# A change to a kernel

A Trainium2 kernel in raw Bass. Each change is traced through the code before it is run; then its result is given, and at the end why.

## The inputs

From the reference program:

~~~python
kernel_name = 'mk_gnn_preln_d4_gnn_r32_9c6296'
~~~

The reference program's inputs, by name, type and shape:

~~~text
x: float32 [3125, 128]
src: int32 [50000]
dst: int32 [50000]
edge_attr_16: float32 [50000, 16]
edge_attr_4: float32 [50000, 4]
edge_attr_8: float32 [50000, 8]
node_type_4: int32 [3125]
L1_gnn_W1: float32 [160, 128]
L1_gnn_b1: float32 [128]
L1_gnn_W2: float32 [128, 128]
L1_gnn_b2: float32 [128]
L2_gnn_W_l: float32 [128, 128]
L2_gnn_b_l: float32 [128]
L2_gnn_W_r: float32 [128, 128]
L2_gnn_b_r: float32 [128]
L2_gnn_att: float32 [4, 32]
L2_gnn_bias: float32 [128]
L3_gnn_W_up_s: float32 [32, 32]
L3_gnn_W_up_v: float32 [32, 32]
L3_gnn_W_r1: float32 [8, 8]
L3_gnn_W_r2: float32 [8, 128]
L3_gnn_W_dn_s: float32 [64, 64]
L3_gnn_W_dn_v: float32 [64, 32]
L3_gnn_W_sk_s: float32 [4, 32, 64]
L3_gnn_W_sk_v: float32 [4, 32, 32]
~~~

## The kernel

This version passes the check below. Parts that the changes do not touch are left out, as marked.

~~~python
from contextlib import ExitStack
import concourse.bass as bass
from concourse import mybir
F32 = mybir.dt.float32
BF16 = mybir.dt.bfloat16
I32 = mybir.dt.int32
ALU = mybir.AluOpType
ACT = mybir.ActivationFunctionType
AX = mybir.AxisListType.X
P = 128
NODES, D = 3125, 128
EDGES = 50000
NBLK = -(-NODES // P)
NPAD = NBLK * P
NT = -(-EDGES // P)
NV = NT + NBLK - 1
VB = 5
NB = NV // VB
DEPTH = 3
# ... lines 20 to 23 left out
VG = -(-NV // P)
VW = VG * P
WG = [min(P, NV - g * P) for g in range(VG)]
HEADS, C = 4, 32
N_ATTR = 16 + 4 + 8
LAYERS = 3
SPECIES = 4
CH = 6
ROWS = 18 + 4 + 8
SH, RAD = 18, 22
# ... lines 34 to 36 left out
MSG = 256
SUM_SCALE = 16.0 ** -0.5 * 8.0 ** -0.5 * 64.0 ** -0.5 * 32.0 ** 0.5
OUTW = 160
# ... lines 40 to 44 left out
SUBW = 16
# ... lines 46 to 49 left out
KEYS = NBLK * SUBW
BANKS = 8
HOTS = 2 * VB
# ... lines 53 to 59 stand in the diff
SPLIT = ((0, 2), (2, 11), (11, 35), (35, 59), (59, NB))
DSLOT = 64
assert CB * CHUNKS == NBLK
assert NB * VB == NV and (NB - PEEL) % DEPTH == 0 and 24 <= SLOT and AB * VB == NVA
def gnn_program(nc, x, edge_ids, last_dst, edge_attrs, species, w1a, w1b, b1, w2, row_params, wlr, wup,
                wr1, wr2, wdn_a, wdn_b, wsk, out):
    ctx = ExitStack()
    with ctx:
        def sb(name, shape, dt=F32):
            return ctx.enter_context(nc.sbuf_tensor(name, shape, dt))
        def sem(name):
            return ctx.enter_context(nc.semaphore(name))
        def dram(name, shape, dt=F32):
            return nc.dram_tensor(name, shape, dt).ap()
        tables = [dram(f"table{i}", [NPAD, D]) for i in range(2)]
        adjacency = dram("adjacency", [NBLK, P, ABLK])
# ... lines 76 to 81 stand in the diff
        HB = sb("HB", [P, NBLK * HW])
        H = HB[:, 0:NBLK * D].rearrange("p (b d) -> p b d", b=NBLK)
        HT_AT = NV * 8 + NPAD + 136
        RX = sb("RX", [P, HT_AT + 2 * NV * HEADS + 80])
# ... lines 86 to 92 stand in the diff
        invalid_neg = sb("invalid_neg", [P, VG, P])
        begins = sb("begins", [P, 4 * NT + 600])
        src_idx = sb("src_idx", [P, NV + 1], I32)
# ... lines 96 to 100 left out
        iota = sb("iota", [P, P])
        iota_h = sb("iota_h", [P, KEYS + P], mybir.dt.int16)
        zeros_b = sb("zeros_b", [P, KEYS], BF16)
        stv = sb("stv", [P, 6, 4])
        stvi = sb("stvi", [P, 2, 4], I32)
        small = sb("small", [P, 8, NBLK])
# ... lines 107 to 111 left out
        means = sb("means", [P, NBLK, 32])
        tv = sb("tv", [P, 6, VG])
        tvi = sb("tvi", [P, VG], I32)
        vrow = sb("vrow", [4, P], I32)
        rowi = begins[0:1, 0:2 * NT + 600].bitcast(I32)
# ... lines 117 to 123 left out
        wr1_s = sb("wr1_s", [P, P])
        wr2_s = sb("wr2_s", [8 * VB, VB, P])
        wdna_s, wdnb_s = sb("wdna_s", [P, 96]), sb("wdnb_s", [P, 64])
        PS = ctx.enter_context(nc.psum_tensor("PS", [P, 8, 512], F32))
        PSF = PS[:, :, :].rearrange("p a b -> p (a b)")
        def view(t, offset, dims, parts=P, dt=None):
            t, at = t if isinstance(t, tuple) else (t, 0)
            width = 1
            for n in t.shape[1:]:
                width *= n
            return bass.AP(t, offset + at, [[width, parts]] + [list(d) for d in dims])
# ... lines 135 to 138 left out
        H_OF = [H0, H1, H]
# ... lines 140 to 162 left out
        BATCH_OF = []
# ... lines 164 to 169 left out
        PM = view(RX, 0, [[8, NV], [1, 8]])
# ... lines 171 to 175 left out
        MS_AT = NV * HEADS
        MS = view(HT, MS_AT, [[HEADS, NV], [1, HEADS]])
        hid = view(RX, 0, [[1, NPAD]])
        bias2 = rows_s[:, 0:D]
        att = rows_s[:, D:2 * D]
        gat_bias = rows_s[:, 2 * D:3 * D]
# ... lines 182 to 190 stand in the diff
            n = sum(on_dve(i) == on_dve(f) for i in range(f + 1))
# ... lines 192 to 219 stand in the diff
        NEAR_AT = 5888
        assert RADIAL_AT + RG * P <= 7680 and NEAR_AT + DEPTH * VB * P // 2 <= SH * (NV + 1)
        def score_rows(i):
            return view(G, i * VB * D, [[D, VB], [1, D]]) if i < DEPTH else view(SCR, ROWS_AT + (i - DEPTH) * VB * D, [[D, VB], [1, D]])
        def near(i):
            return view(AT, NEAR_AT + i * VB * P // 2, [[1, VB * P // 2]]).bitcast(mybir.dt.int16)
        radial = view(SCR, RADIAL_AT, [[P, RG], [1, P]])
        END_AT = 2 * NV * HEADS
        PARTS = 3 * 8
        PART_AT = 0
# ... lines 230 to 236 stand in the diff
        def OHW(p):
            return view(SCR, OHW_AT + p * VB * P // 2, [[1, VB * P // 2]]).bitcast(BF16).rearrange("p (v n) -> p v n", v=VB)
# ... lines 239 to 249 left out
        def bc(ap_tensor, offset, dims, parts=P):
            return view(ap_tensor, offset, dims, parts)
        S = {}
        def s(name):
            if name not in S:
                S[name] = sem(name)
            return S[name]
# ... lines 257 to 273 left out
        def load_all(eng):
# ... lines 275 to 277 left out
            eng.dma_start(rows_s[:], row_params.partition_broadcast(P)).then_inc(s("weights_loaded"), 16)
# ... lines 279 to 284 left out
        def _(sp):
            sp.dma_start(rowi[:, 0:NT], last_dst).then_inc(s("last_loaded"), 16)
            sp.wait_ge(s("x_tail_zeroed"), 1)
# ... lines 288 to 300 stand in the diff
                sp.wait_ge(s("evacuated"), BANKS + PER_BLK * (b + 1))
# ... lines 302 to 311 stand in the diff
                    sp.wait_ge(s("table_ready"), CHUNKS * i + c + 1)
                    sp.dma_start(tables[i][c * CB * P:(c + 1) * CB * P, :].rearrange("(b p) d -> p b d", p=P),
                                 src[:, c * CB:(c + 1) * CB]).then_inc(s("table_written"), 16)
                if i == 0:
                    sp.wait_ge(s("attrs_summed"), NB)
# ... lines 317 to 338 stand in the diff
                    for k in range(NB):
# ... lines 340 to 346 stand in the diff
                            sp.wait_ge(s("conv_weights_made"), k - DEPTH + 1)
                        sp.dma_start(bc(SCR, CH_AT + p * P, [[1, P]], 8 * VB),
                                     radial_hidden[bass.ds(k * 8 * VB, 8 * VB), :]).then_inc(s(f"hidden_back{p}"), 16)
# ... lines 350 to 358 left out
        def _(pool):
            pool.memset(X[:, NBLK - 1, :], 0.0).then_inc(s("x_tail_zeroed"), 1)
            pool.iota(iota_i[:], pattern=[[1, P]], base=0, channel_multiplier=0).then_inc(s("iota_made"), 1)
            pool.iota(tvi[:], pattern=[[P, VG]], base=0, channel_multiplier=1).then_inc(s("iota_made"), 1)
# ... lines 363 to 372 stand in the diff
            pool.wait_ge(s("pairs_found"), 1)
            for g in range(4):
                for j in range(TPS):
                    at = bass.IndirectOffsetOnAxis(ap=stvi[:, j, g:g + 1], axis=0)
                    pool.indirect_dma_start(sup_ids(g)[:, j], None, edge_ids, at).then_inc(s("pair_ids_in"), 16)
            pool.wait_ge(s("tiles_found"), 1)
            for g in range(VG):
                at = bass.IndirectOffsetOnAxis(ap=tvi[:, g:g + 1], axis=0)
                pool.indirect_dma_start(id_rows(g), None, edge_ids, at).then_inc(s("ids_in"), 16)
# ... lines 382 to 388 stand in the diff
                pool.wait_ge(s("maxima_placed"), 1)
                for k0, k1 in SPLIT:
                    v0, n = VB * k0, VB * (k1 - k0)
                    pm = view(RX, 8 * v0, [[8, n], [1, 8]])
                    left = view(SCR, LEFT8_AT, [[8, n], [1, 8]])
                    part = lambda j: parts(v0, n)[:, :, 8 * j:8 * j + 8]
# ... lines 395 to 401 left out
            def done(ins):
# ... lines 403 to 416 stand in the diff
                                            bass.IndirectOffsetOnAxis(ap=src_idx[:, v:v + 1], axis=0)).then_inc(s(f"score_gathered{i}"), 16)
            pool.wait_ge(s("species_loaded"), 32)
            pool.tensor_copy(view(AT, SPECIES_AT, [[1, NPAD]]), view(AT, SPECIES_AT, [[1, NPAD]]).bitcast(I32)).then_inc(s("species_ready"), 1)
# ... lines 420 to 435 left out
        def _(act):
            load_all(act)
            def norm_part(n):
                to = H_OF[0][:, :, 0:D] if n == 0 else H
# ... lines 440 to 446 left out
            def copy_idx(name, k, p, m):
# ... lines 448 to 450 left out
                act.copy(gather_idx[:, p, :], src_idx[:, bass.ds(VB * k, VB)]).then_inc(s(f"{name}_idx_ready"), 1)
# ... lines 452 to 456 left out
            for f in range(N_FILL):
                if f == ACT_FILLS:
                    norm_part(0)
                if not on_dve(f):
# ... lines 461 to 467 stand in the diff
                b = u // PER_BLK
                if u % PER_BLK == 0 and b >= RING:
                    act.wait_ge(s(f"block_moved{b % RING}"), 16 * (b // RING))
                act.copy(adj(b % RING)[:, :, u % PER_BLK * SUBW:(u % PER_BLK + 1) * SUBW],
                         PS[:, u % BANKS, 0:KEYS].rearrange("p (s d) -> p s d", d=SUBW)).then_inc(s("evacuated"), 1)
# ... lines 473 to 487 left out
            for k in range(NB):
# ... lines 489 to 491 left out
                if 1 <= k <= RG // 2:
                    act.wait_ge(s("hidden_pre_made"), k)
                    act.activation(view(SCR, RADIAL_AT + (k - 1) * 256, [[1, 256]]), PS[:, 7, 256:512], ACT.Silu,
                                   scale=8.0 ** -0.5).then_inc(s("radial_hidden_ready"), 1)
# ... lines 496 to 512 left out
            def weights_and_hot(k, p):
                act.wait_ge(s("conv_weights_made"), k + 1)
                act.copy(bc(SCR, W_AT + p * VB * P, [[1, VB * P]]), bc(PS, 5 * 512, [[1, VB * P]])).then_inc(s("conv_weights"), 1)
                if late(k, DEPTH):
# ... lines 517 to 523 stand in the diff
                act.activation(oh, oh, ACT.Relu, bias=1.0, scale=-1.0).then_inc(s("conv_hot"), 1)
            batches(act, conv)
            weights_and_hot(NB - 1, LAST[0])
# ... lines 527 to 540 left out
        def _(dve):
            steps = [0]
            def done(ins):
                steps[0] += 1
                ins.then_inc(s("dve_step"), 1)
                dve.wait_ge(s("dve_step"), steps[0])
            def mark(ins):
                steps[0] += 1
                ins.then_inc(s("dve_step"), 1)
                return steps[0]
            def norm(n):
                to = H_OF[0][:, :, 0:D] if n == 0 else H
# ... lines 553 to 603 left out
            dve.tensor_scalar(stv[:, 1, 0:2], stv[:, 1, 0:2], float(NVA), None, ALU.min).then_inc(s("pair_blocks_ready"), 1)
# ... lines 605 to 609 left out
            dve.tensor_copy(tvi[:], tv[:, 2, :]).then_inc(s("tiles_found"), 1)
            done(dve.tensor_tensor(tv[:, 3, :], tv[:, 0, :], tv[:, 2, :], ALU.subtract))
            done(dve.tensor_scalar(tv[:, 4, :], tv[:, 3, :], float(NBLK - 1), None, ALU.min))
# ... lines 613 to 619 stand in the diff
                done(dve.tensor_scalar(rowi[:, 0:NB], view(begins, B0 + q, [[VB, NB]], 1).bitcast(I32), 5 * q, None, ALU.logical_shift_left))
                done(dve.tensor_tensor(block_words[:], block_words[:], rowi[:, 0:NB], ALU.bitwise_or))
# ... lines 622 to 627 left out
            for r in range(2):
                words = bank_words[:, r * AB:(r + 1) * AB]
                for q in range(VB):
                    to = some if q else words
# ... lines 632 to 637 left out
            for g in range(4):
# ... lines 639 to 653 left out
                done(dve.memset(small[:, 7, :], 0.0))
            for g in range(VG):
                dve.wait_ge(s("ids_in"), 16 * VG)
# ... lines 657 to 681 stand in the diff
                    dve.wait_ge(s("fill_turned"), f + 1)
                    dst, src = fill_copy(f)
# ... lines 684 to 693 stand in the diff
                dve.wait_ge(s(f"radial_rows_stored{i}"), 32)
# ... lines 695 to 702 left out
            done(dve.memset(H0[:, :, D:HW], 1.0))
# ... lines 704 to 735 stand in the diff
                dve.wait_ge(s("block_summed"), n + 1)
# ... lines 737 to 741 left out
                dve.scalar_tensor_tensor(new, ps[:, 0:D], inv_deg[:, 1, b:b + 1], H_OF[i][:, b, 0:D], ALU.mult, ALU.add).then_inc(s("block_updated"), 1)
# ... lines 743 to 745 left out
            for n in range(LAYERS * NBLK):
# ... lines 747 to 760 stand in the diff
            dve.tensor_tensor(means[:, :, 16:32], means[:, :, 16:32], view(inv_deg, NBLK, [[1, NBLK], [0, 16]]), ALU.mult).then_inc(s("means_ready"), 1)
# ... lines 762 to 764 left out
            row = lambda i: rows_s[:, i * D:(i + 1) * D]
# ... lines 766 to 782 left out
            for g in range(7):
# ... lines 784 to 787 left out
                if (4 * g + w) // CB > 4 * g // CB:
                    dve.wait_ge(s("xl_copied"), g + 1)
                    dve.memset(small[:, 6, :], 0.0).then_inc(s("table_ready"), 1)
# ... lines 791 to 793 left out
            done(dve.scalar_tensor_tensor(H[:], H[:], 0.2, H[:], ALU.mult, ALU.max))
            done(dve.tensor_tensor(H[:], H[:], view(rows_s, D, [[0, NBLK], [1, D]]), ALU.mult))
# ... lines 796 to 802 stand in the diff
            def begin(g):
# ... lines 804 to 841 left out
            dve.wait_ge(s("scored"), NB)
            dve.wait_ge(s("own_copied"), NB)
            flat = lambda t, at, step=1: view(t, at + (N16 - 1 if step < 0 else 0), [[step, N16]])
            dve.wait_ge(s("scores_turned"), 1)
            for g in range(VG):
                w = WG[g]
                ins = dve.tensor_tensor(view(HB, g * HEADS * P, [[P, HEADS], [1, P]], w), view(PS, g * 512, [[P, HEADS], [1, P]], w),
                                        view(invalid_neg, g * P, [[0, HEADS], [1, P]], w), ALU.add)
# ... lines 850 to 856 stand in the diff
                dve.tensor_copy(view(HT, END_AT + (0 * VG + g) * 4, [[1, 4]]), view(SCR, PRE_AT + g * 512 + P - 1, [[P, 4]]))
                dve.tensor_copy(view(HT, END_AT + (1 * VG + g) * 4, [[1, 4]]), view(SCR, SUF_AT + g * 512, [[P, 4]]))
# ... lines 859 to 895 left out
            dve.memset(small[:, 6, :], 0.0).then_inc(s("maxima_ready"), 1)
            dve.wait_ge(s("maxima_turned"), 1)
            for g in range(VG):
                w = WG[g]
                ms = view(HT, MS_AT + g * P * HEADS, [[1, HEADS], [HEADS, w]])
                ins = dve.tensor_tensor(ms, ms, view(PS, g * 512, [[P, HEADS], [1, w]]), ALU.max)
# ... lines 902 to 916 stand in the diff
            dve.wait_ge(s("sum_done"), NB)
# ... lines 918 to 924 left out
            dve.tensor_tensor(self_prob[:], self_score[:], node_max[:], ALU.subtract).then_inc(s("self_below_max"), 1)
# ... lines 926 to 965 left out
            def where_to_add(k):
                word = dve.value_load(block_words[0:1, bass.ds(k, 1)])
                at = [dve.snap(((word >> (5 * q)) & 31) * MSG, min_val=0, max_val=(NBLK - 1) * MSG) for q in range(VB)]
# ... lines 969 to 978 left out
            def message(k, p, m):
# ... lines 980 to 983 left out
                at, adds = (ahead.pop() if ahead else where_to_add(k - 1)) if late(k, 1) else (None, None)
# ... lines 985 to 1013 left out
            for b in range(NBLK):
# ... lines 1015 to 1021 left out
                if b in (HALVES[0][1] + 2, NBLK - 1):
                    half = int(b == NBLK - 1)
                    b0, b1 = HALVES[half]
                    at = lambda c, dims: view(SCR, b0 * OUTW + c, [[OUTW, b1 - b0]] + dims)
# ... lines 1026 to 1031 left out
                    dve.tensor_tensor(xv, xv, at(64, [[1, 32], [32, 3]]), ALU.add).then_inc(s("result_ready"), 1)
        @block.tensor
        def _(pe):
            def turn_h(n):
                for b in range(NBLK):
# ... lines 1037 to 1039 left out
                        elif b == 4 * ACT_GROUPS:
                            pe.wait_ge(s("normed_dve"), n + 2)
# ... lines 1042 to 1048 stand in the diff
            pe.matmul(PS[:, 0, 0:NT], ones_row[:], rowf[:, 0:NT], start=True, stop=True).then_inc(s("ends_spread"), 1)
            pe.wait_ge(s("pair_blocks_ready"), 1)
# ... lines 1051 to 1065 left out
            for f in range(N_FILL):
                g, j = FILLS[f]
                if 2 <= f < 6:
# ... lines 1069 to 1089 stand in the diff
                pe.wait_ge(s("evacuated"), room)
                for q in range(VB):
# ... lines 1092 to 1098 left out
                    pe.matmul(PSF[:, bass.ds(bank, KEYS)], src_hot(v, 1), key_hot(v, 1), start=False, stop=False,
                              skip_group_check=True).then_inc(s("visit_built"), 1)
            def attr_sums(k):
# ... lines 1102 to 1112 stand in the diff
            pe.wait_ge(s("sage_ready"), 1)
            for n, (i, b, slot, fetch) in enumerate(STEPS):
# ... lines 1115 to 1234 left out
            def sums(k, p):
# ... lines 1236 to 1268 left out
def kernel(x, src, dst, edge_attr_16, edge_attr_4, edge_attr_8, node_type_4, L1_gnn_W1, L1_gnn_b1, L1_gnn_W2, L1_gnn_b2,
# ... lines 1270 to 1279 left out
    attrs = np.zeros((NT * P, N_ATTR), f32)
# ... lines 1281 to 1317 left out
~~~

## The check

Each version is built for the chip and then run in the instruction-level simulator with its race detector on. The run must end, and the outputs must be finite and agree with the reference within bounds. A version can fail by a data race, a semaphore race, a deadlock, NaN or inf, wrong values, a read of memory that it has not written, or a refusal by the build. The simulator fills memory that was never written with NaN and refuses most reads of bytes that still belong to an earlier tile.

## Change 1, to the kernel above

~~~diff
--- before.py
+++ after.py
@@ -53,7 +53,9 @@
 RING = 3
 ABLK = NBLK * P
 HW = D + 4
-SA = 17
+TABLES = VB
+TWIN_W = 51
+SENT_W = 49
 VPG = P // 8
 RG = -(-NV // VPG)
 ROWS_RING = 5
@@ -76,6 +78,8 @@
         gathered_rows = dram("gathered_rows", [NB, P, VB * D])
         radial_rows = dram("radial_rows", [VG * P, 8 * P])
         radial_hidden = dram("radial_hidden", [VPG * RG * 8, P])
+        sender_of_visit = dram("sender_of_visit", [VG * P * P], mybir.dt.int16)
+        sent_sums = [dram(f"sent_sums{q}", [NPAD + P, SENT_W]) for q in range(TABLES)]
         dst_in_block = dram("dst_in_block", [VG * P * P], mybir.dt.int16)
         block_of_visit = dram("block_of_visit", [VG, P], I32)
         X = sb("X", [P, NBLK, D])
@@ -86,7 +90,7 @@
         HT = (RX, HT_AT)
         SCR = sb("SCR", [P, 7680])
         AT = sb("AT", [P, ROWS, NV + 1])
-        EI = sb("EI", [P, 5, VW])
+        EI = sb("EI", [P, 4, VW])
         G = sb("G", [P, DEPTH, VB, D])
         OH = sb("OH", [P, DEPTH, VB, P])
         dst_rows = sb("dst_rows", [P, VG, 3, P])
@@ -182,9 +186,9 @@
         attr_rows = view(SCR, 0, [[N_ATTR * P, 2], [1, N_ATTR * P]])
         def id_rows(g):
             return view(HT, g * 3 * P, [[1, 3 * P]]).bitcast(I32)
-        FILLS = [(g, j) for g in range(VG) for j in range(2)] + [(g, j) for g in range(VG) for j in range(2, 9)]
+        FILLS = [(g, 0) for g in range(VG)] + [(g, j) for g in range(VG) for j in range(1, 6)]
         N_FILL = len(FILLS)
-        ACT_FILLS = 18
+        ACT_FILLS = 12
         def on_dve(f):
             return f >= ACT_FILLS and f % 2 == 0
         def copies(f):
@@ -192,28 +196,44 @@
             return s("fill_copied_dve" if on_dve(f) else "fill_copied_act"), n
         def fill_copy(f):
             g, j = FILLS[f]
-            n = 1 if j == 1 else 4
-            if j < 2:
+            n = 4
+            if j == 0:
                 w = P
-                dst = view(EI, 4 * j * VW + g * P, [[VW, n], [1, w]])
+                dst = view(EI, g * P, [[VW, n], [1, w]])
             else:
                 w = min(P, NV + 1 - g * P)
-                row = (0, 4, 8, 12, SH, RAD, RAD + 4)[j - 2]
+                row = (0, 4, 8, 12, SH)[j - 1]
                 dst = view(AT, row * (NV + 1) + g * P, [[NV + 1, n], [1, w]])
             return dst, view(PS, (2 + f % 6) * 512, [[P, n], [1, w]])
-        def OHS(p):
-            return view(OH, p * VB * P, [[P, VB], [1, P]])
-        def products(p):
-            return view(SCR, p * VB * NBLK * SA, [[NBLK * SA, VB], [SA, NBLK], [1, SA]])
         OHD_AT = 0
-        PARTS3_AT = OHD_AT + 2 * VB * P // 2
-        SBH_AT = PARTS3_AT + 2 * VB * 24
-        LEFT_AT = SBH_AT + 2 * VB * NBLK
-        assert LEFT_AT + 2 * VB * 16 <= DEPTH * VB * D
+        EQ_AT = DEPTH * VB * P // 2
+        TWINS_AT = EQ_AT + 2 * VB * P // 2
+        LEFT_AT = TWINS_AT + 2 * VB * 26
+        FLAG_AT = LEFT_AT + 2 * VB * 16
+        assert FLAG_AT + 3 * VB <= 4 * NT + 600
+        SUMS_AT = RAD * (NV + 1)
+        SENT_AT = SUMS_AT + DEPTH * VB * TWIN_W
+        SHIFT_AT = SENT_AT + DEPTH * VB
+        LIMIT_AT = SHIFT_AT + NV + 1
+        assert LIMIT_AT + 16 <= ROWS * (NV + 1) and VB * TWIN_W <= 512
+        ZERO_AT = RAD * (NV + 1)
+        def sender(i):
+            return view(begins, i * VB * P // 2, [[1, VB * P // 2]]).bitcast(mybir.dt.int16)
+        def twin_hot(p):
+            return view(begins, EQ_AT + p * VB * P // 2, [[1, VB * P // 2]]).bitcast(BF16).rearrange("p (v n) -> p v n", v=VB)
+        def twin_sums(i):
+            return view(AT, SUMS_AT + i * VB * TWIN_W, [[TWIN_W, VB], [1, TWIN_W]])
+        sent_to = [view(AT, SENT_AT + i * VB, [[1, VB]]).bitcast(I32) for i in range(DEPTH)]
+        key_shift = view(AT, SHIFT_AT, [[1, NV]])
+        limits = view(AT, LIMIT_AT, [[0, VB], [1, 2]])
+        marks = view(AT, LIMIT_AT + 2, [[0, VB], [1, 3]])
+        dummy = view(AT, LIMIT_AT + 5, [[1, 1]])
         def OHD(p):
             return view(G, OHD_AT + p * VB * P // 2, [[1, VB * P // 2]]).bitcast(BF16).rearrange("p (v n) -> p v n", v=VB)
         def attr_parts(p):
-            return view(G, PARTS3_AT + p * VB * 24, [[1, VB * 24]]).bitcast(BF16).rearrange("p (v n) -> p v n", v=VB)
+            return view(begins, TWINS_AT + p * VB * 26, [[1, VB * 26]]).bitcast(BF16).rearrange("p (v n) -> p v n", v=VB)
+        def sent(q):
+            return view(RX, q * NBLK * SENT_W, [[1, NBLK * SENT_W]])
         Z_AT = 0
         ROWS_AT = 2 * VB * D
         RADIAL_AT = ROWS_AT + (ROWS_RING - DEPTH) * VB * D
@@ -230,7 +250,7 @@
         LEFT8_AT = PART_AT + NV * PARTS // 2
         OHW_AT = LEFT8_AT + 8 * VB * max(b - a for a, b in SPLIT)
         SUM8_AT = OHW_AT + DEPTH * VB * P // 2
-        BACK = 5
+        BACK = ROWS_RING
         assert SUM8_AT + 8 * NBLK <= 7680
         def parts(v, n):
             return view(SCR, PART_AT, [[1, NV * PARTS // 2]]).bitcast(BF16)[:, v * PARTS:(v + n) * PARTS].rearrange("p (v n) -> p v n", v=n)
@@ -288,13 +308,14 @@
             sp.dma_start(X[:, 0:NBLK - 1, :], x[0:(NBLK - 1) * P, :].rearrange("(b p) d -> p b d", p=P)).then_inc(s("x_loaded"), 16)
             sp.dma_start(X[0:NODES - (NBLK - 1) * P, NBLK - 1, :], x[(NBLK - 1) * P:NODES, :]).then_inc(s("x_loaded"), 16)
             sp.wait_ge(s("blocks_turned"), 1)
-            sp.dma_start(block_of_visit, vrow[:, 0:P]).then_inc(s("blocks_out"), 16)
-            sp.wait_ge(s("blocks_out"), 16)
-            sp.dma_start(rowi[:, 2 * NT:2 * NT + VW], block_of_visit.rearrange("g v -> (g v)").rearrange("(o n) -> o n", o=1)).then_inc(s("blocks_in"), 16)
+            sp.dma_start(block_of_visit, vrow[:, 0:P]).then_inc(s("blocks_moved"), 16)
+            sp.wait_ge(s("blocks_moved"), 16)
+            sp.dma_start(rowi[:, 2 * NT:2 * NT + VW], block_of_visit.rearrange("g v -> (g v)").rearrange("(o n) -> o n", o=1)).then_inc(s("blocks_moved"), 16)
             for g in range(VG):
                 sp.wait_ge(s("kinds_ready"), g + 1)
-                sp.dma_start(dst_in_block[g * P * P:(g + 1) * P * P].rearrange("(p n) -> p n", p=P),
-                             view(RX, 20 * P + g * P // 2, [[1, P // 2]]).bitcast(mybir.dt.int16)).then_inc(s("near_stored"), 16)
+                for to, at in ((dst_in_block, 20 * P), (sender_of_visit, 22 * P)):
+                    sp.dma_start(to[g * P * P:(g + 1) * P * P].rearrange("(p n) -> p n", p=P),
+                                 view(RX, at + g * P // 2, [[1, P // 2]]).bitcast(mybir.dt.int16)).then_inc(s("rows16_stored"), 16)
                 sp.wait_ge(s(f"attrs_in{g % 2}"), 16 * (g // 2 + 1))
                 sp.dma_start(radial_rows[g * P:(g + 1) * P, :], view(SCR, (g % 2) * N_ATTR * P + 20 * P, [[1, 8 * P]])).then_inc(s(f"radial_rows_stored{g % 2}"), 16)
             for b in range(NBLK):
@@ -302,10 +323,21 @@
                 sp.dma_start(adjacency[b], view(RX, b % RING * ABLK, [[1, ABLK]])).then_inc(s(f"block_moved{b % RING}"), 16)
             for r in range(RING):
                 sp.wait_ge(s(f"block_moved{r}"), 16 * len(range(r, NBLK, RING)))
+            for q in range(TABLES):
+                sp.dma_start(sent_sums[q].rearrange("(p n) d -> p (n d)", p=P), view(AT, ZERO_AT, [[1, (NBLK + 1) * SENT_W]])).then_inc(s("sent_cleared"), 16)
+            sp.wait_ge(s("rows16_stored"), 32 * VG)
             for n, (i, b, slot, fetch) in enumerate(STEPS):
+                for k in BATCH_OF[n]:
+                    if k >= DEPTH:
+                        sp.wait_ge(s("attrs_hot"), k - DEPTH + 1)
+                    sp.dma_start(sender(k % DEPTH), sender_of_visit[k * VB * P:(k + 1) * VB * P].partition_broadcast(P)).then_inc(s(f"row16_in{k % DEPTH}"), 16)
                 if fetch:
                     sp.wait_ge(s("block_summed"), n - RING + 1)
                     sp.dma_start(view(RX, slot * ABLK, [[1, ABLK]]), adjacency[b]).then_inc(s(f"block_moved{slot}"), 16)
+            sp.wait_ge(s("block_summed"), LAYERS * NBLK)
+            for q in range(TABLES):
+                sp.wait_ge(s(f"scattered{q}"), 16 * NB)
+                sp.dma_start(sent(q), sent_sums[q][0:NPAD, :].rearrange("(p n) d -> p (n d)", p=P)).then_inc(s("sent_in"), 16)
             for i in range(2):
                 src = XL
                 for c in range(CHUNKS):
@@ -317,22 +349,22 @@
                     sp.dma_start(view(AT, SPECIES_AT, [[1, NPAD]]).bitcast(I32), species.partition_broadcast(P)).then_inc(s("species_loaded"), 16)
                     sp.dma_start(view(AT, SKIP_AT, [[1, SPECIES * OUTW]]), wsk).then_inc(s("species_loaded"), 16)
                     sp.dma_start(radial, radial_rows.rearrange("v (a e) -> (v a) e", e=P)[0:RG * P, :].rearrange("(g p) e -> p g e", p=P)).then_inc(s("radial_loaded"), 16)
-                    sp.wait_ge(s("radial_zeroed"), 1)
+                    sp.wait_ge(s("ones_made"), 4)
                     for j in range(VPG):
                         sp.dma_start(wr1_s[8 * j:8 * j + 8, 8 * j:8 * j + 8], wr1.rearrange("(a q) c -> a q c", q=VB)[:, 0, 0:8]).then_inc(s("radial_loaded"), 16)
                     for k in range(NB + DEPTH):
                         if k < NB:
                             if k >= DEPTH:
                                 sp.wait_ge(s("z_hot"), k - DEPTH + 1)
-                            sp.dma_start(near(k % DEPTH), dst_in_block[k * VB * P:(k + 1) * VB * P].partition_broadcast(P)).then_inc(s(f"near_in{k % DEPTH}"), 16)
+                            sp.dma_start(near(k % DEPTH), dst_in_block[k * VB * P:(k + 1) * VB * P].partition_broadcast(P)).then_inc(s(f"row16_in{k % DEPTH}"), 16)
                         if k >= DEPTH:
                             i, m = (k - DEPTH) % ROWS_RING, (k - DEPTH) // ROWS_RING
                             sp.wait_ge(s(f"score_gathered{i}"), 16 * VB * (m + 1))
-                            sp.dma_start(gathered_rows[k - DEPTH], score_rows(i).rearrange("p a b -> p (a b)")).then_inc(s(f"rows_stored{i}"), 16)
+                            sp.dma_start(gathered_rows[k - DEPTH], score_rows(i).rearrange("p a b -> p (a b)")).then_inc(s(f"rows_moved{i}"), 16)
                     sp.wait_ge(s("radial_hidden_ready"), RG // 2)
                     sp.dma_start(radial_hidden.rearrange("(g p) e -> p g e", p=P), radial).then_inc(s("hidden_stored"), 16)
                     for i in range(ROWS_RING):
-                        sp.wait_ge(s(f"rows_stored{i}"), 16 * len(range(i, NB, ROWS_RING)))
+                        sp.wait_ge(s(f"rows_moved{i}"), 16 * len(range(i, NB, ROWS_RING)))
                     sp.wait_ge(s("hidden_stored"), 16)
                     sp.wait_ge(s("probs_ready"), 1)
                     sp.wait_ge(s("maxima_placed"), 1)
@@ -340,7 +372,7 @@
                         if k >= BACK:
                             sp.wait_ge(s("sum_hot"), k - BACK + 1)
                         sp.dma_start(view(HT, k % BACK * VB * D, [[1, VB * D]]),
-                                     gathered_rows[k]).then_inc(s(f"rows_back{k % BACK}"), 16)
+                                     gathered_rows[k]).then_inc(s(f"rows_moved{k % BACK}"), 16)
                 if i == 1:
                     def load_hidden(k, p, m):
                         if late(k, DEPTH):
@@ -363,10 +395,11 @@
             pool.iota(rowi[:, NT:2 * NT], pattern=[[1, NT]], base=0, channel_multiplier=0).then_inc(s("iota_made"), 1)
             pool.memset(ident[:], 0.0).then_inc(s("ident_zeroed"), 1)
             pool.memset(ones_row[:], 1.0).then_inc(s("ones_made"), 1)
-            pool.memset(AT[:, 16:18, :], 1.0).then_inc(s("ones_made"), 1)
-            pool.iota(iota_h[:, 0:KEYS], pattern=[[1, KEYS]], base=1, channel_multiplier=0).then_inc(s("key_iota_made"), 1)
-            pool.iota(iota_h[:, KEYS:KEYS + P], pattern=[[1, P]], base=0, channel_multiplier=0).then_inc(s("key_iota_made"), 1)
-            pool.memset(zeros_b[:], 0.0).then_inc(s("zeros_made"), 1)
+            pool.iota(iota_h[:, 0:KEYS], pattern=[[1, KEYS]], base=1, channel_multiplier=0).then_inc(s("iota_made"), 1)
+            pool.iota(iota_h[:, KEYS:KEYS + P], pattern=[[1, P]], base=0, channel_multiplier=0).then_inc(s("iota_made"), 1)
+            pool.memset(zeros_b[:], 0.0).then_inc(s("ones_made"), 1)
+            pool.memset(view(AT, ZERO_AT, [[1, (NBLK + 1) * SENT_W]]), 0.0).then_inc(s("ones_made"), 1)
+            pool.memset(wr1_s[:], 0.0).then_inc(s("ones_made"), 1)
             pool.wait_ge(s("ident_zeroed"), 1)
             pool.affine_select(out=ident[:], in_=ident[:], compare_op=ALU.not_equal, fill=1.0, base=0,
                                pattern=[[-1, P]], channel_multiplier=1).then_inc(s("ident_made"), 1)
@@ -382,7 +415,7 @@
             for g in range(VG):
                 at = bass.IndirectOffsetOnAxis(ap=tvi[:, g:g + 1], axis=0)
                 if g >= 2:
-                    pool.wait_ge(s("fill_turned"), 2 * VG + 7 * (g - 1))
+                    pool.wait_ge(s("fill_turned"), VG + 5 * (g - 1))
                     pool.wait_ge(s(f"radial_rows_stored{g % 2}"), 16 * (g // 2))
                 pool.indirect_dma_start(view(SCR, (g % 2) * N_ATTR * P, [[1, N_ATTR * P]]), None, edge_attrs, at).then_inc(s(f"attrs_in{g % 2}"), 16)
             def split_all():
@@ -403,14 +436,21 @@
                 steps[0] += 1
                 ins.then_inc(s("split_step"), 1)
                 pool.wait_ge(s("split_step"), steps[0])
-            pool.memset(wr1_s[:], 0.0).then_inc(s("radial_zeroed"), 1)
+            pool.wait_ge(s("sent_cleared"), 16 * TABLES)
+            for k in range(NB):
+                pool.wait_ge(s("sent_placed"), k + 1)
+                for q in range(VB):
+                    if k >= 1:
+                        pool.wait_ge(s(f"scattered{q}"), 16 * k)
+                    pool.indirect_dma_start(sent_sums[q], bass.IndirectOffsetOnAxis(ap=sent_to[k % DEPTH][:, q:q + 1], axis=0),
+                                            twin_sums(k % DEPTH)[:, q, 0:SENT_W], None, compute_op=ALU.add).then_inc(s(f"scattered{q}"), 16)
             pool.wait_ge(s("idx_made"), 1)
             pool.wait_ge(s("table_written"), written(1))
             for k in range(NB):
                 i, m = k % ROWS_RING, k // ROWS_RING
                 if k >= ROWS_RING:
                     pool.wait_ge(s("z_read"), k - ROWS_RING + 1)
-                    pool.wait_ge(s(f"rows_stored{i}"), 16 * m)
+                    pool.wait_ge(s(f"rows_moved{i}"), 16 * m)
                 for q in range(VB):
                     v = VB * k + q
                     pool.indirect_dma_start(score_rows(i)[:, q], None, tables[0],
@@ -461,7 +501,7 @@
                     act.wait_ge(s("fill_turned"), f + 1)
                     dst, src = fill_copy(f)
                     act.copy(dst, src).then_inc(s("fill_copied_act"), 1)
-            act.wait_ge(s("near_stored"), 16 * VG)
+            act.wait_ge(s("rows16_stored"), 32 * VG)
             for u in range(SUBS):
                 end = act.value_load(end_words[0:1, u:u + 1], min_val=1, max_val=NVA)
                 act.wait_ge(s("visit_built"), end)
@@ -517,7 +557,7 @@
                     act.wait_ge(s("message_sums"), VB * (k - DEPTH + 1))
                     gate(act)
                 for q in range(VB):
-                    ins = act.activation(OH[:, p, q, :], iota[:], ACT.Abs, bias=view(EI, 3 * VW + VB * k + q, [[1, 1]]), scale=-1.0)
+                    ins = act.activation(OH[:, p, q, :], iota[:], ACT.Abs, bias=view(EI, 2 * VW + VB * k + q, [[1, 1]]), scale=-1.0)
                 ins.then_inc(s("conv_distance"), 1)
                 act.wait_ge(s("conv_distance"), k + 1)
                 oh = OH[:, p].rearrange("p a b -> p (a b)")
@@ -613,7 +653,7 @@
             dve.tensor_scalar(tv[:, 5, :], tv[:, 4, :], -float(P), None, ALU.mult).then_inc(s("blocks_ready"), 1)
             dve.wait_ge(s("blocks_in_psum"), 1)
             dve.tensor_copy(vrow[:, 0:P], PS[0:4, 1, 0:P]).then_inc(s("blocks_turned"), 1)
-            dve.wait_ge(s("blocks_in"), 16)
+            dve.wait_ge(s("blocks_moved"), 32)
             B0 = 2 * NT
             done(dve.tensor_copy(block_words[:], view(begins, B0, [[VB, NB]], 1).bitcast(I32)))
             for q in range(1, VB):
@@ -657,25 +697,29 @@
                 dr = dst_rows[:, g]
                 idr = id_rows(g)
                 done(dve.tensor_copy(dr.rearrange("p a b -> p (a b)"), idr))
-                st = [view(RX, (5 * g + i) * P, [[1, P]]) for i in range(5)]
+                st = [view(RX, (5 * g + i) * P, [[1, P]]) for i in range(4)]
                 dve.tensor_copy(st[0], dr[:, 0])
                 dve.tensor_scalar(view(HT, 1536, [[1, P]]).bitcast(I32), idr[:, 0:P], 7, None, ALU.arith_shift_right)
                 dve.tensor_scalar(view(HT, 1664, [[1, P]]).bitcast(I32), idr[:, 0:P], 127, None, ALU.bitwise_and)
-                done(dve.tensor_scalar(st[3], dr[:, 1], tv[:, 5, g:g + 1], None, ALU.add))
-                va, vb, vc = (view(HT, 1792 + 128 * i, [[1, P]]) for i in range(3))
-                dve.tensor_copy(view(RX, 20 * P + g * P // 2, [[1, P // 2]]).bitcast(mybir.dt.int16), st[3])
-                dve.tensor_copy(st[2], view(HT, 1664, [[1, P]]).bitcast(I32))
+                done(dve.tensor_scalar(st[2], dr[:, 1], tv[:, 5, g:g + 1], None, ALU.add))
+                va, vb, vc, vd = (view(HT, 1792 + 128 * i, [[1, P]]) for i in range(4))
+                row16 = lambda at: view(RX, at + g * P // 2, [[1, P // 2]]).bitcast(mybir.dt.int16)
+                dve.tensor_copy(row16(20 * P), st[2])
+                dve.tensor_copy(vd, view(HT, 1664, [[1, P]]).bitcast(I32))
                 dve.tensor_copy(vc, view(HT, 1536, [[1, P]]).bitcast(I32))
-                done(dve.tensor_scalar(va, st[3], 0.0, None, ALU.is_ge))
-                done(dve.scalar_tensor_tensor(vb, st[3], float(P - 1), va, ALU.is_le, ALU.mult))
-                done(dve.scalar_tensor_tensor(vc, vb, -64.0, vc, ALU.mult, ALU.add))
-                dve.tensor_scalar(st[1], vc, 64.0, None, ALU.add)
+                done(dve.tensor_scalar(va, st[2], 0.0, None, ALU.is_ge))
+                done(dve.scalar_tensor_tensor(vb, st[2], float(P - 1), va, ALU.is_le, ALU.mult))
                 dve.tensor_scalar(invalid_neg[:, g, :], vb, 1.0, BIG, ALU.subtract, ALU.mult)
+                done(dve.scalar_tensor_tensor(vc, vd, float(NBLK), vc, ALU.mult, ALU.add))
+                done(dve.scalar_tensor_tensor(vc, iota[:], -1.0, vc, ALU.mult, ALU.add))
+                done(dve.scalar_tensor_tensor(vc, vc, -float(NPAD), vb, ALU.add, ALU.mult))
+                done(dve.scalar_tensor_tensor(st[1], vc, float(NPAD), iota[:], ALU.add, ALU.add))
+                dve.tensor_copy(row16(22 * P), st[1])
                 done(dve.tensor_tensor(va, dr[:, 1], dr[:, 2], ALU.not_equal))
-                dve.tensor_tensor(st[4], va, vb, ALU.mult).then_inc(s("kinds_ready"), 1)
+                dve.tensor_tensor(st[3], va, vb, ALU.mult).then_inc(s("kinds_ready"), 1)
             dve.wait_ge(s("x_loaded"), 32)
             norm(0)
-            dve.wait_ge(s("fill_copied_act"), 2 * VG)
+            dve.wait_ge(s("fill_copied_act"), VG)
             dve.tensor_copy(src_idx[:], EI[:, 0, 0:NV + 1]).then_inc(s("idx_made"), 1)
             for f in range(N_FILL):
                 if on_dve(f):
@@ -684,10 +728,10 @@
                     dve.tensor_copy(dst, src).then_inc(s("fill_copied_dve"), 1)
             for f in (N_FILL - 2, N_FILL - 1):
                 dve.wait_ge(*copies(f))
-            dve.wait_ge(s("ones_made"), 2)
+            dve.wait_ge(s("ones_made"), 4)
             def one_hot(dst, kind, k):
                 return dve.tensor_tensor(dst, view(iota, 0, [[0, VB], [1, P]]), view(EI, kind * VW + VB * k, [[1, VB], [0, P]]), ALU.is_equal)
-            dve.wait_ge(s("key_iota_made"), 2)
+            dve.wait_ge(s("iota_made"), 5)
             dve.wait_ge(s("keys_copied"), 4)
             dve.wait_ge(s("fill_turned"), N_FILL)
             for i in range(2):
@@ -704,32 +748,62 @@
             done(dve.tensor_tensor(X[:], X[:], H0[:, :, 0:D], ALU.add))
             dve.memset(small[:, 7, :], 0.0).then_inc(s("sage_ready"), 1)
             dve.wait_ge(s("evacuated"), BANKS + SUBS)
-            dve.memset(PS[:, 2, :], 0.0)
             dve.memset(PS[:, 4:8, :], 0.0).then_inc(s("sums_zeroed"), 1)
             dve.wait_ge(s("visit_built"), NVA)
+            step2 = view(tv, 0, [[1, 1]])
+            cc = lambda i: view(AT, LIMIT_AT + 8 + i, [[1, 1]])
+            done(dve.tensor_scalar(cc(1), step2, 64.0, None, ALU.is_ge))
+            done(dve.scalar_tensor_tensor(cc(2), cc(1), -64.0, step2, ALU.mult, ALU.add))
+            done(dve.tensor_scalar(cc(3).bitcast(I32), cc(2), -2.0, 190.0, ALU.mult, ALU.add))
+            done(dve.tensor_scalar(cc(4).bitcast(I32), cc(3).bitcast(I32), 23, None, ALU.logical_shift_left))
+            dve.memset(view(AT, LIMIT_AT + 2, [[1, 1]]), 1.0)
+            dve.tensor_scalar(dummy, step2, float(NPAD), None, ALU.add)
+            done(dve.tensor_tensor(view(AT, LIMIT_AT + 4, [[1, 1]]), cc(4), cc(1), ALU.mult))
+            done(dve.tensor_tensor(view(AT, LIMIT_AT + 3, [[1, 1]]), cc(4), view(AT, LIMIT_AT + 4, [[1, 1]]), ALU.subtract))
+            done(dve.tensor_scalar(cc(5), cc(1), 1.0e-25, None, ALU.mult))
+            dve.scalar_tensor_tensor(view(AT, LIMIT_AT, [[1, 1]]), view(AT, LIMIT_AT + 3, [[1, 1]]), 2.0, cc(5), ALU.mult, ALU.add)
+            done(dve.tensor_scalar(cc(6), cc(1), -1.0e38, 1.0e38, ALU.mult, ALU.add))
+            dve.scalar_tensor_tensor(view(AT, LIMIT_AT + 1, [[1, 1]]), view(AT, LIMIT_AT + 4, [[1, 1]]), 2.0, cc(6), ALU.mult, ALU.add)
+            dve.tensor_scalar(key_shift, EI[:, 1, 0:NV], dummy, None, ALU.subtract)
+            for p in range(2):
+                ins = dve.tensor_copy(attr_parts(p)[:, :, 48:51], marks)
+            done(ins)
             def attr_batch(k):
                 p = k % 2
                 if k >= 2:
                     dve.wait_ge(s("attrs_summed"), k - 1)
-                attrs = lambda n: view(AT, VB * k, [[1, VB], [NV + 1, n]])
+                attrs = view(AT, VB * k, [[1, VB], [NV + 1, 16]])
                 part = lambda j: attr_parts(p)[:, :, j * 16:(j + 1) * 16]
-                left = view(G, LEFT_AT + p * VB * 16, [[16, VB], [1, 16]])
-                sbh = lambda dims: view(G, SBH_AT + p * VB * NBLK, dims)
-                dve.tensor_copy(part(0), attrs(16))
-                split = mark(dve.tensor_tensor(sbh([[NBLK, VB], [1, NBLK]]), view(iota, 0, [[0, VB], [1, NBLK]]),
-                                               view(EI, VW + VB * k, [[1, VB], [0, NBLK]]), ALU.is_equal))
-                one_hot(OHS(p), 2, k)
+                left = view(begins, LEFT_AT + p * VB * 16, [[16, VB], [1, 16]])
+                split = mark(dve.tensor_copy(part(0), attrs))
+                dve.wait_ge(s(f"row16_in{k % DEPTH}"), 16 * (k // DEPTH + 1))
+                for q in range(VB):
+                    dve.tensor_scalar(twin_hot(p)[:, q], sender(k % DEPTH)[:, q * P:(q + 1) * P], EI[:, 1, VB * k + q:VB * k + q + 1], None, ALU.is_equal)
                 dve.wait_ge(s("dve_step"), split)
-                split = mark(dve.tensor_tensor(left, attrs(16), part(0), ALU.subtract))
-                dve.tensor_tensor(products(p), sbh([[NBLK, VB], [1, NBLK], [0, SA]]),
-                                  view(AT, VB * k, [[1, VB], [0, NBLK], [NV + 1, SA]]), ALU.mult)
+                split = mark(dve.tensor_tensor(left, attrs, part(0), ALU.subtract))
+                for q in range(3):
+                    dve.tensor_scalar(OHD(p)[:, q], iota_h[:, KEYS:KEYS + P], view(EI, 2 * VW + VB * k + q, [[1, 1]]), None, ALU.is_equal)
                 dve.wait_ge(s("dve_step"), split)
                 split = mark(dve.tensor_copy(part(1), left))
-                for q in range(VB):
-                    dve.tensor_scalar(OHD(p)[:, q], iota_h[:, KEYS:KEYS + P], view(EI, 3 * VW + VB * k + q, [[1, 1]]), None, ALU.is_equal)
+                for q in range(3, VB):
+                    dve.tensor_scalar(OHD(p)[:, q], iota_h[:, KEYS:KEYS + P], view(EI, 2 * VW + VB * k + q, [[1, 1]]), None, ALU.is_equal)
                 dve.wait_ge(s("dve_step"), split)
                 done(dve.tensor_tensor(left, left, part(1), ALU.subtract))
                 dve.tensor_copy(part(2), left).then_inc(s("attrs_hot"), 1)
+            def place(k):
+                sums = twin_sums(k % DEPTH)
+                both = view(begins, FLAG_AT, [[2, VB], [1, 2]])
+                first = view(begins, FLAG_AT + 2 * VB, [[1, VB]])
+                dve.wait_ge(s("twins_summed"), k + 1)
+                if k >= DEPTH:
+                    for q in range(TABLES):
+                        dve.wait_ge(s(f"scattered{q}"), 16 * (k - DEPTH + 1))
+                dve.tensor_copy(sums, view(PS, (2 + k % 2) * 512, [[TWIN_W, VB], [1, TWIN_W]])).then_inc(s("twins_copied"), 1)
+                dve.wait_ge(s("twins_copied"), k + 1)
+                done(dve.tensor_tensor(both, sums[:, :, SENT_W:TWIN_W], limits, ALU.is_lt))
+                done(dve.tensor_tensor(first, both[:, :, 0], both[:, :, 1], ALU.mult))
+                done(dve.tensor_tensor(first, first, key_shift[:, VB * k:VB * (k + 1)], ALU.mult))
+                dve.tensor_scalar(sent_to[k % DEPTH], first, dummy, None, ALU.add).then_inc(s("sent_placed"), 1)
             def update_block(n):
                 i, b = STEPS[n][0:2]
                 ps = PS[:, n % 2, :]
@@ -747,14 +821,20 @@
                 if n + 1 < LAYERS * NBLK:
                     for k in BATCH_OF[n + 1]:
                         attr_batch(k)
+                        place(k - 1)
                 update_block(n)
+            place(NB - 1)
             dve.wait_ge(s("attrs_summed"), NB)
-            by_src = view(PS, 2 * 512, [[SA, NBLK], [1, SA]])
+            dve.wait_ge(s("sent_in"), 16 * TABLES)
+            for q in range(1, TABLES):
+                done(dve.tensor_tensor(sent(0), sent(0), sent(q), ALU.add))
+            by_src = view(RX, 0, [[SENT_W, NBLK], [1, SENT_W]])
             by_dst = view(PS, 4 * 512, [[DSLOT, NBLK], [16, 3], [1, 16]])
-            done(dve.tensor_scalar(small[:, 0, :], by_src[:, :, 16], 1.0, None, ALU.max))
+            done(dve.tensor_scalar(small[:, 0, :], by_src[:, :, 48], 1.0, None, ALU.max))
             done(dve.reciprocal(inv_deg[:, 0, :], small[:, 0, :]))
-            dve.tensor_copy(means[:, :, 0:16], by_src[:, :, 0:16])
+            dve.tensor_tensor(means[:, :, 0:16], by_src[:, :, 0:16], by_src[:, :, 16:32], ALU.add)
             done(dve.tensor_copy(means[:, :, 16:32], by_dst[:, :, 0, :]))
+            dve.tensor_tensor(means[:, :, 0:16], means[:, :, 0:16], by_src[:, :, 32:48], ALU.add)
             done(dve.tensor_tensor(means[:, :, 16:32], means[:, :, 16:32], by_dst[:, :, 1, :], ALU.add))
             done(dve.tensor_tensor(means[:, :, 16:32], means[:, :, 16:32], by_dst[:, :, 2, :], ALU.add))
             done(dve.tensor_tensor(means[:, :, 0:16], means[:, :, 0:16], view(inv_deg, 0, [[1, NBLK], [0, 16]]), ALU.mult))
@@ -796,7 +876,7 @@
             done(dve.tensor_reduce(self_score[:], H[:].rearrange("p b (h c) -> p b h c", h=HEADS), AX, ALU.add))
             dve.tensor_copy(XR[:, :, D:XR_W], self_score[:]).then_inc(s("xr_ready"), 1)
             def hot_by_dst(k):
-                dve.wait_ge(s(f"near_in{k % DEPTH}"), 16 * (k // DEPTH + 1))
+                dve.wait_ge(s(f"row16_in{k % DEPTH}"), 16 * (len(range(k % DEPTH, NB, DEPTH)) + k // DEPTH + 1))
                 if k >= DEPTH:
                     dve.wait_ge(s("z_made"), k - DEPTH + 1)
                 dve.tensor_scalar(view(OH, k % DEPTH * VB * P, [[1, VB * P]]), near(k % DEPTH), tv[:, 0, 0:1], None, ALU.is_equal).then_inc(s("z_hot"), 1)
@@ -850,7 +930,7 @@
             done(ins)
             dve.wait_ge(s("hidden_stored"), 16)
             for i in range(DEPTH, ROWS_RING):
-                dve.wait_ge(s(f"rows_stored{i}"), 16 * len(range(i, NB, ROWS_RING)))
+                dve.wait_ge(s(f"rows_moved{i}"), 16 * len(range(i, NB, ROWS_RING)))
             dve.tensor_tensor_scan(flat(SCR, PRE_AT), flat(begins, 0), flat(HB, 0), -BIG, ALU.add, ALU.max)
             done(dve.tensor_tensor_scan(flat(SCR, SUF_AT, -1), flat(begins, 1, -1), flat(HB, 0, -1), -BIG, ALU.add, ALU.max))
             for g in range(VG):
@@ -902,15 +982,15 @@
             done(ins)
             done(dve.tensor_tensor(ES, ES, MS, ALU.subtract))
             dve.tensor_scalar(ES, ES, 0.0, None, ALU.min).then_inc(s("below_max"), 1)
-            dve.tensor_tensor(PM[:, :, HEADS:8], MS, view(EI, 4 * VW, [[1, NV], [0, HEADS]]), ALU.mult).then_inc(s("maxima_placed"), 1)
+            dve.tensor_tensor(PM[:, :, HEADS:8], MS, view(EI, 3 * VW, [[1, NV], [0, HEADS]]), ALU.mult).then_inc(s("maxima_placed"), 1)
             dve.memset(PS[:, 0:5, :], 0.0).then_inc(s("sums_zeroed"), 1)
             dve.wait_ge(s("probs_ready"), 1)
             for k in range(NB):
                 p = k % DEPTH
                 if k >= DEPTH:
                     dve.wait_ge(s("sum_done"), k - DEPTH + 1)
-                one_hot(OH[:, p], 3, k).then_inc(s("one_hot_made"), 1)
-                dve.wait_ge(s(f"rows_back{k % BACK}"), 16 * (k // BACK + 1))
+                one_hot(OH[:, p], 2, k).then_inc(s("one_hot_made"), 1)
+                dve.wait_ge(s(f"rows_moved{k % BACK}"), 16 * (len(range(k % BACK, NB, ROWS_RING)) + k // BACK + 1))
                 gg = view(G, p * VB * D, [[D, VB], [C, HEADS], [1, C]])
                 dve.tensor_tensor(gg, view(HT, k % BACK * VB * D, [[D, VB], [C, HEADS], [1, C]]),
                                   view(RX, 8 * VB * k, [[8, VB], [1, HEADS], [0, C]]), ALU.mult).then_inc(s("sum_hot"), 1)
@@ -1042,7 +1122,7 @@
                     ins = pe.transpose(PS[:, b // 4, (b % 4) * P:(b % 4 + 1) * P], H[:, b, :], ident[:])
                     if b % 4 == 3 or b == NBLK - 1:
                         ins.then_inc(s("h_turned"), 1)
-            pe.wait_ge(s("ones_made"), 2)
+            pe.wait_ge(s("ones_made"), 1)
             pe.wait_ge(s("pair_ends_ready"), 1)
             pe.matmul(PS[:, 2, 0:2 * NS], ones_row[:], sup_rows, start=True, stop=True).then_inc(s("pair_ends_spread"), 1)
             pe.wait_ge(s("ends_ready"), 1)
@@ -1069,21 +1149,20 @@
                     pe.wait_ge(s("keys_copied"), f - 1)
                 if j == 0:
                     pe.wait_ge(s("kinds_ready"), g + 1)
-                if j == 2:
+                if j == 1:
                     pe.wait_ge(s(f"attrs_in{g % 2}"), 16 * (g // 2 + 1))
                 if f >= 6:
                     pe.wait_ge(*copies(f - 6))
-                n = 4 if j != 1 else 1
-                for i in range(n):
-                    if j < 2:
-                        src = view(RX, (5 * g + 4 * j + i) * P, [[1, P]])
+                for i in range(4):
+                    if j == 0:
+                        src = view(RX, (5 * g + i) * P, [[1, P]])
                     else:
-                        src = view(SCR, (g % 2) * N_ATTR * P + (4 * (j - 2) + i) * P, [[1, P]])
+                        src = view(SCR, (g % 2) * N_ATTR * P + (4 * (j - 1) + i) * P, [[1, P]])
                     ins = pe.transpose(PS[:, 2 + f % 6, i * P:(i + 1) * P], src, ident[:])
                 ins.then_inc(s("fill_turned"), 1)
             for f in (N_FILL - 2, N_FILL - 1):
                 pe.wait_ge(*copies(f))
-            pe.wait_ge(s("zeros_made"), 1)
+            pe.wait_ge(s("ones_made"), 4)
             for k in range(AB):
                 here, after = (pe.value_load(bank_words[0:1, r * AB + k:r * AB + k + 1]) for r in range(2))
                 room = pe.value_load(room_words[0:1, k:k + 1], min_val=2, max_val=SUBS + 1)
@@ -1102,11 +1181,14 @@
                 p = k % 2
                 word = pe.value_load(block_words[0:1, k:k + 1])
                 pe.wait_ge(s("attrs_hot"), k + 1)
+                if k >= 2:
+                    pe.wait_ge(s("twins_copied"), k - 1)
                 for q in range(VB):
-                    pe.matmul(PS[:, 2, 0:NBLK * SA], OHS(p)[:, q], products(p)[:, q], start=False, stop=False, skip_group_check=True)
+                    ins = pe.matmul(PS[:, 2 + p, q * TWIN_W:(q + 1) * TWIN_W], twin_hot(p)[:, q], attr_parts(p)[:, q, 0:TWIN_W], start=True, stop=True)
+                ins.then_inc(s("twins_summed"), 1)
                 for q in range(VB):
                     b = (word >> (5 * q)) & 31
-                    ins = pe.matmul(PSF[:, bass.ds(b * DSLOT + 4 * 512, 48)], OHD(p)[:, q], attr_parts(p)[:, q],
+                    ins = pe.matmul(PSF[:, bass.ds(b * DSLOT + 4 * 512, 48)], OHD(p)[:, q], attr_parts(p)[:, q, 0:48],
                                     start=False, stop=False, skip_group_check=True)
                 ins.then_inc(s("attrs_summed"), 1)
             pe.wait_ge(s("evacuated"), BANKS + SUBS)
~~~

### Trace

1. Hunks in order.
- Constants: SA goes; TABLES=5, TWIN_W=51, SENT_W=49 arrive.
- DRAM: sender_of_visit and five sent_sums tables of [3328, 49].
- EI loses a row; its kinds are renumbered 0 to 3.
- Fills: six per g instead of nine. AT rows 22 to 29 are no longer filled and now hold SUMS, SENT, SHIFT, LIMIT and a zero block at ZERO_AT. `begins` takes sender, twin_hot, parts, left and flags.
- SP: blocks_moved, rows16_stored, sent_cleared, row16_in, sent_in, rows_moved.
- Pool: merged iota_made and ones_made, a zero memset in AT, scatter loop.
- ACT: counts and EI kind.
- DVE: sender key, limit arithmetic, attr_batch, place, final sum.
- PE: fills, twin matmuls in banks 2 and 3.

2. Sizes. NBLK=25, NPAD=3200, NT=391, NV=415, VB=5, NB=83, VG=4, VW=512. An AT row is 416 words, 30 rows are 12480. RAD=22, so SUMS_AT=22*416=9152. SENT_AT=9152+3*5*51=9917. SHIFT_AT=9932. LIMIT_AT=9932+416=10348, used to 10364. In `begins`: EQ_AT=960, TWINS_AT=1600, LEFT_AT=1860, FLAG_AT=2020, end 2035, within 2164. Both asserts hold; 5*51=255 fp32 fits one PSUM bank.

3. Merged semaphores: can a wait be met by the wrong increment? blocks_moved: SP waits 16 before issuing the second DMA, DVE waits 32, so one is in flight at a time. rows16_stored: two DMAs per g, total 128, waited only as `32 * VG`, the full total. Both are sound.

4. row16_in{p}. Sender DMA k waits `attrs_hot` >= k-2, and DVE raises that only after batch k-3 consumed its load, so slot p never has two loads in flight. For p=0 the sender count is 28; the near wait starts at 16*(28+1). Near loads follow SP's wait on `scattered{q}` at 16*83, which needs all placements and hence all sender loads consumed. Counts agree.

5. rows_moved{i}. Store k+5 follows a gather for which the pool waited 16*m on the same semaphore; loads back start only after SP waits for all stores. For i=0 there are len(range(0,83,5))=17 stores, and the first load is waited at 16*18. Load k waits `sum_hot` k-4, so one per slot. Closed.

6. ones_made has four increments, all pool memsets: ones_row, zeros_b, AT zeros, wr1_s. PE waits 1 for ones_row, the first of them on the pool queue; later consumers wait 4. iota_made totals five; DVE waits 5.

7. The zero block: who writes it and who reads it? The pool writes `pool.memset(view(AT, ZERO_AT, [[1, (NBLK + 1) * SENT_W]]), 0.0)`, i.e. words 9152 up to 9152+26*49=10426. SP reads the same 1274 words five times, in `sp.dma_start(sent_sums[q]..., view(AT, ZERO_AT, ...)).then_inc(s("sent_cleared"), 16)`. Memset before DMA: PE waits ones_made 4 before building visits, visit_built leads to evacuated, and SP waits on evacuated before the block moves. That direction is ordered.

8. The other direction: do later writers of 9152..10425 wait for the reads? The residents are twin_sums 9152..9916, sent_to 9917..9931, key_shift 9932..10346 and the limits with scratch 10348..10363. Every one lies inside the zero block. The only wait on sent_cleared in the diff is the pool's `pool.wait_ge(s("sent_cleared"), 16 * TABLES)`, before the scatters. The name is new, so no unchanged line can wait on it under that name.

9. DVE's first writes there: after `dve.wait_ge(s("evacuated"), BANKS + SUBS)`, the PS memset and `dve.wait_ge(s("visit_built"), NVA)`, it executes `cc(1)` at word 10357, then cc(2) to cc(6), marks at 10350 to 10352, limits at 10348 and 10349, dummy at 10353, and all of key_shift. Nothing in between waits on SP.

10. SP's side at that moment: it needs the last evacuated count too, then issues the store of adjacency block 24, then waits `block_moved{r}` for all three slots, and only then issues the clearing DMAs. Evacuated gates both sides; it does not order them against each other. The Trainium skill's DMA page gives about 2 us of fixed cost per DMA, mostly the write receipt, so the clears are issued after that last block store has completed, while DVE is already free to run its small ops. DVE writes and DMA reads of the same bytes are therefore unordered.

11. Could a wait reach DVE indirectly? row16_in comes from sender DMAs that SP issues after the clears, but DVE's row16_in wait sits in attr_batch, after the limit and key_shift writes. The place(0) copy into twin_sums lacks a sent_cleared wait as well, since its scattered waits start at k>=3. Nothing closes this for the limit and `key_shift` writes.

12. Consequence in values: if DVE wins, nonzero key_shift and limits go into sent_sums in place of zeros, and later accumulates add onto them. Words 9932 to 10363 are offsets 780 to 1211 of 1274, which is rows 15 to 24 of each partition's 26-row group; these are mostly real node rows. So wrong values would follow too, but the unordered pair comes first.

13. Remaining places. Scatter: indices within one DMA must be unique, says the DMA page's accumulate rule; unflagged partitions go to `dummy`, which is NPAD plus the partition index, so they are distinct. Successive scatters into one table wait `scattered{q}` 16*k. PSUM: twin matmul k writes bank 2+k%2 after twins_copied k-1, so DVE reads the other bank. sent(q) fills RX words 0..6124, loaded after block_summed 75. The BATCH_OF contents and the lines before the step loop (743 to 745) are left out, so which batch runs ahead there is not settled.

14. Build: 16-bit matmul operands, int16 comparison against an fp32 pointer scalar, and integer shifts resemble forms already used; no refusal is visible in the printed lines.

15. Weighing: the lasting fault is DVE writing key_shift and limits over words that the sent_cleared DMAs read, with no order on any schedule. Corrupt sums rank second as its consequence. Forecast: the race detector reports an unordered access on AT.

Verdict before the run: it fails with a data race (chance of passing: 5 in 100).

### Result

The version failed with a data race.

~~~text
RaceCondition: Single-core race (core 0)
READ(AT) without proper synchronization with prior op WRITE(AT) which is DVE instruction #1845, but this READ is only synchronized with DVE instructions through #1840. The current op is SDMA packets on HWDGE queue of SP (qSPDynamicHW) engines 0,1,2,3,4,5,6,7,8,9,10,11,12,13,14,15 (#42 on engine 0).
Prior Instruction I-10005 : DVE TensorScalarPtr wait:S[visit_built]>=395 out=[dt.float32@AT_set+10357:[[12480, 128], [1, 1]]] in=[dt.float32@tv_set:[[24, 128], [1, 1]], 64] op0=AluOpType.is_ge reverse0=False op1=AluOpType.bypass reverse1=False apply_transpose=False is_tensor_scalar_addr=False is_scalar_tensor_tensor=False is_tensor_tensor_scan=False negate_second_output=False  update:S[dve_step]++1
Current Instruction I-133 :  SP DMACopy wait:S[block_moved2]>=128 out=[dt.float32@sent_sums0_set:[[1274, 128], [1, 1274]]] in=[dt.float32@AT_set+9152:[[12480, 128], [1, 1274]]] queue=qSPDynamicHW mode=Copy oob_is_err=True cce_op=AluOpType.bypass single_packet=False ant_dge_precooked=True  update:S[sent_cleared]+=16
~~~

## Trying a fix

Steps 8 to 10 found it: DVE #1845, `cc(1)` at AT word 10357, is unordered with SP's `sent_cleared` DMA, whose source is 1274 words from 9152. DVE must wait for all five reads before its first write there, which also covers `key_shift` and `place`.

~~~diff
--- before.py
+++ after.py
@@ -751,4 +751,5 @@
             dve.memset(PS[:, 4:8, :], 0.0).then_inc(s("sums_zeroed"), 1)
             dve.wait_ge(s("visit_built"), NVA)
+            dve.wait_ge(s("sent_cleared"), 16 * TABLES)
             step2 = view(tv, 0, [[1, 1]])
             cc = lambda i: view(AT, LIMIT_AT + 8 + i, [[1, 1]])
~~~

The full count of 80 means every clearing DMA has finished reading, and all DVE writes in the zero block follow the wait. SP reaches the clears through ACT's evacuations and its own block moves, none of which needs a later DVE step, so no cycle appears. The pool's wait for the same count is unaffected. The remaining risk is a second fault in the batch order, which rests on left-out `BATCH_OF` lines. Chance of passing: 85 in 100.

The patched version deadlocked.

~~~text
DeadlockException: Deadlock detected!
simulate(): machine quiescent with 52 timeline(s) still parked — deadlock:
  core 0 I-11174: parked on SemWait { wait: SyncWait { sync_type: semaphore, id: 226, ant_name: Some("twins_summed"), wait_mode: sem_ge_imm, wait_value: Some(26), wait_reg: None }, receive_overhead_ns: 11 }
  core 0 I-1640: parked on SemWait { wait: SyncWait { sync_type: semaphore, id: 163, ant_name: Some("sent_placed"), wait_mode: sem_ge_imm, wait_value: Some(26), wait_reg: None }, receive_overhead_ns: 8 }
  core 0 I-241: parked on SemWait { wait: SyncWait { sync_type: semaphore, id: 119, ant_name: Some("attrs_hot"), wait_mode: sem_ge_imm, wait_value: Some(28), wait_reg: None }, receive_overhead_ns: 0 }
  core 0 I-27635: parked on DeviceAcquire { device: Engine { engine: PE, component: WAIT_STAGE }, role: OTHER, parts: DeviceParts { mask: 65535, mode: 0 } }
[cut]
~~~

### A second try, on top of the first

The first cure stands: the race is gone, and a deadlock that it hid now shows. DVE has hot batch 26 and stands in `place(25)`, which waits `twins_summed` 26. The pool waits `sent_placed` 26 and SP waits `attrs_hot` 28, both behind DVE. The loop calls `place(k - 1)` before `update_block(n)`. `attr_batch(26)` needs only batch 24 summed, but `place(25)` needs PE to have summed batch 25. Batch 25 likely shares a step of `BATCH_OF` with 26 at the first layer change, after 25 blocks, where PE likely needs the update that DVE still holds back. The message is cut and names no PE wait. The repair places only batches of steps whose update is done: those of `BATCH_OF[n]`, after `update_block(n)`. That also makes the final `place(NB - 1)` redundant.

~~~diff
--- before.py
+++ after.py
@@ -823,7 +823,7 @@
                     for k in BATCH_OF[n + 1]:
                         attr_batch(k)
-                        place(k - 1)
                 update_block(n)
-            place(NB - 1)
+                for k in BATCH_OF[n]:
+                    place(k)
             dve.wait_ge(s("attrs_summed"), NB)
             dve.wait_ge(s("sent_in"), 16 * TABLES)
~~~

DVE now gives PE the update of step n before it asks for that step's twin sums, so the layer change can proceed. Each batch is still placed once and in order. PE's batch j needs only `place(j - 2)`, which comes in an earlier step while a step holds at most two batches. The risks are a left-out step with three batches, a PE order other than the likely one, and faults later in the run that the deadlock hid. Chance of passing: 77 in 100.

The patched version passed the check.

The runs confirm both orders: after the first try the race report was gone, and after the second the check passed; the patched version was not run on a chip. It cures both faults. It gives up an overlap, since DVE now waits for the clears and places sums after the block update. The zero block could instead lie in words 10364 to 12479, where the printed residents leave 2116 words for its 1274. The shared step of batches 25 and 26, and what PE waited for, rest on left-out lines. "names no PE wait" is inexact: I-27635 is parked on PE's `WAIT_STAGE`, though without a semaphore's name.

## Why change 1 failed

Two rules decide the case. By the Trainium skill's overview page, engines run in parallel and synchronise only through semaphores, so a gate that two engines both pass does not by itself order them against each other. Before the change no clearing DMA read `AT`, and DVE kept no scratch in those words, so no order between the two was needed.

The second fault is a cycle of waits, which the race had hidden. DVE runs its instructions in program order. A wait on PE's sums must therefore not stand in front of the DVE step that PE needs in order to reach them. `place(k - 1)` stood before `update_block(n)`; placing the batches of `BATCH_OF[n]` after that call instead ended the deadlock. Before the change nothing in that loop waited for twin sums.

A chip can be harmed by the first fault (not run): if DVE writes first, key and limit values enter `sent_sums` as starting values and the accumulating DMAs add to them.

The trace in hindsight. The forecast of a data race was right, and steps 7 to 10 decided it. Step 11 also named the copy of `place(0)` into `twin_sums`; the patched version orders it too, since it follows the added wait on the same engine. What the trace did not find is the deadlock: step 13 left the order of the batches open, and no step set the wait on `twins_summed` in `place` against `update_block(n)`. The wrong sums of step 12 stay not run. Step 13's distinct dummy rows rest on `tv[:, 0, 0:1]` holding the partition index, which is filled in left-out lines; the pass fits that reading but does not test it alone.

To carry over. When a change uses one buffer range both as the source of a DMA and as later scratch, add up both ranges, and look for a wait before the first scratch write that is met only once the DMA has completed, be it on the DMA's own semaphore or on a step ordered after it. When it also adds a wait to a loop, check that the awaited engine, to reach the awaited increment, does not need a step that stands behind that wait.
